# A change to a kernel

A Trainium2 kernel in raw Bass. Each change is traced through the code before it is run; then its result is given, and at the end why.

## The inputs

From the reference program:

~~~python
kernel_name = 'mk_adj_resnorm_d1_adj_r2_04494c'
_drawn_inputs = setup_inputs
def setup_inputs(seed: int=0):
    np.random.seed(seed)
    _w = jnp.asarray
    def _rec_inputs():
        import jax
        import jax.numpy as jnp
        _gk = jax.random.key(seed)
        x = -0.001003 + 1 * jax.random.normal(jax.random.fold_in(_gk, 1), (4096, 128), jnp.float32)
        _a = jax.random.bernoulli(jax.random.fold_in(_gk, 2), 0.00390625, (4096, 4096))
        adj = _a.astype(jnp.int32)
        return (x, adj)
    x, adj = _rec_inputs()
    def _L0_gnn_setup():
        import jax, jax.numpy as jnp
        import numpy as np
        IN_FEATURES = 128
        OUT_FEATURES = 128
        N_HEADS = 4
        N_HIDDEN = OUT_FEATURES // N_HEADS
        N_NODES = 3072
        SLOPE = 0.01
        MASK_VAL = -9000000000000000.0
        key = jax.random.key(seed)
        k1, k2, k3, k4 = jax.random.split(key, 4)
        h = jax.random.normal(k1, (N_NODES, IN_FEATURES), dtype=jnp.float32)
        adj_mat = jax.random.randint(k2, (N_NODES, N_NODES), 0, 2, dtype=jnp.int32)
        W = jax.random.normal(k3, (IN_FEATURES, N_HIDDEN * N_HEADS), dtype=jnp.float32) * (1.414 * np.sqrt(2.0 / (IN_FEATURES + N_HIDDEN * N_HEADS)))
        a = jax.random.normal(k4, (N_HEADS, 2 * N_HIDDEN, 1), dtype=jnp.float32) * (1.414 * np.sqrt(2.0 / (2 * N_HIDDEN + 1)))
        return {'h': h, 'adj_mat': adj_mat, 'W': W, 'a': a}
    _L0_gnn_all = _L0_gnn_setup()
    _L0_gnn_in = {k: v for k, v in _L0_gnn_all.items() if k in ('W', 'a')}
    del _L0_gnn_all
    return {'x': x, 'adj': adj, 'L0_gnn_W': _L0_gnn_in['W'], 'L0_gnn_a': _L0_gnn_in['a']}
def setup_inputs(seed=0):
    import zlib
    import numpy as np
    out = dict(_drawn_inputs(seed))
    spreads = {}
    factors = {}
    for name, (base, spread) in spreads.items():
        noise = np.random.default_rng([zlib.crc32(name.encode()), seed]).standard_normal(out[name].shape)
        drawn = base * np.exp(spread * noise) if base else spread * noise
        out[name] = jnp.asarray(drawn.astype(out[name].dtype))
    for name, factor in factors.items():
        out[name] = (out[name] * factor).astype(out[name].dtype)
    return out
~~~

## The kernel

This version passes the check below. Parts that the changes do not touch are left out, as marked.

~~~python
import concourse.bass as bass
from concourse import mybir
from contextlib import ExitStack
def graph_attention_residual_norm(
    nc: bass.Bass,
    x: bass.AP,
    adj: bass.AP,
    W: bass.AP,
    a: bass.AP,
    score_rows: bass.AP,
    out: bass.AP,
):
# ... lines 13 to 20 left out
    AX = mybir.AxisListType
    N, F = x.shape
    H = a.shape[0]
    D = F // H
    K = D + 1
    PARTS = 3
    KP = PARTS * K
    P = 128
    R = 2
    B = N // (P * R)
    T = B * R
    GT = 4
    GB = GT // R
    G = T // GT
    CH = 1024
    NCH = N // CH
    NT = CH // P
    HB = B // 2
    HALF = N // 2
    STEPS = 2 * NT
    GROUPS = H * G
    ALLG = NCH * GROUPS
    ACC = 6
    PER = 2
    BANK = 512
    NB_ACC = NT // PER
    READS = NB_ACC // 2
# ... lines 48 to 70 stand in the diff
        return bool(BY_MATMUL[g % len(BY_MATMUL)])
    def act_stores(k):
        return k < STEPS or k % STEPS in ACT_STORES
    def stores_before(k, by_act):
        return sum(act_stores(i) == by_act for i in range(k))
    act_before = [0]
    dve_before = [0]
    j_groups = [g for g in range(ALLG) if not j_by_matmul(g)]
    j_before = [0]
    for g in range(ALLG):
        act_before.append(act_before[-1] + GT - dve_tiles(g))
        dve_before.append(dve_before[-1] + dve_tiles(g))
        j_before.append(j_before[-1] + (not j_by_matmul(g)))
    def bank_of(s, j):
        return ((s % H) * NB_ACC + j) % ACC
    def reads_before(s, j):
        had = [(s0, j0) for s0 in range(s) for j0 in range(NB_ACC) if bank_of(s0, j0) == bank_of(s, j)]
        return had[-1][0] * READS + had[-1][1] // 2 + 1 if had else None
    ctx = ExitStack()
    with ctx:
        def sb(name, shape, dt):
            return ctx.enter_context(nc.sbuf_tensor(name, shape, dt))
        def pb(name, shape, dt):
            return ctx.enter_context(nc.psum_tensor(name, shape, dt))
        def sem(name):
            return ctx.enter_context(nc.semaphore(name))
        adj_rows = sb("adj_rows", [P, 2, HALF], i32)
        edge_rows = sb("edge_rows", [P, 2, HALF], fp8)
        edges = sb("edges", [P, 2, G, GB * CH * R], u8)
        above = sb("above", [P, CSLOTS, GB * CH * R], u8)
        ij = sb("ij", [P, ISLOTS + JSLOTS, GB * CH * R], u8)
        imat, jmat = ij[:, 0:ISLOTS, :], ij[:, ISLOTS:, :]
        weights = sb("weights", [P, T + 1, H, 2 * KP], bf16)
        srow = sb("srow", [P, 2, CH], fp32)
        heads = sb("heads", [P, NT, H, K], fp32)
        joined = sb("joined", [P, NT, 2, K], fp32)
        y = sb("y", [P, NT, F], fp32)
        rden = sb("rden", [P, NT, H], fp32)
        stats = sb("stats", [P, NT, 6], fp32)
        moments = sb("moments", [P, NT, 2], fp32)
        rstd = sb("rstd", [P, NT], fp32)
        power = sb("power", [P, NT], fp32)
        ident = sb("ident", [P, P], fp32)
        ident16 = sb("ident16", [P, P], bf16)
        ones = sb("ones", [P, P], bf16)
        onesf = sb("onesf", [H, P], fp32)
        wraw = sb("wraw", [P, F], fp32)
        avec = sb("avec", [P, H, 2, D], fp32)
        wprod = sb("wprod", [P, H, 2, D], fp32)
        wa = sb("wa", [P, 2, H], fp32)
        wx = sb("wx", [P, H * K + H], fp32)
        xsum = sb("xsum", [P, XSUMS], fp32)
        t = sb("t", [P, T, H], fp32)
        tneg = sb("tneg", [P, T, H], fp32)
        tbig = sb("tbig", [P, T, H], fp32)
        eA = sb("eA", [P, T, H], fp32)
        eB = sb("eB", [P, T, H], fp32)
        ab = sb("ab", [P, T, H, 2], fp32)
        tmax = sb("tmax", [P, H], fp32)
        tcol = sb("tcol", [H, 1], fp32)
        tdiag = sb("tdiag", [H, H], fp32)
# ... lines 132 to 155 stand in the diff
        def columns(i, j):
            first = (i // R) * CH * R + i % R
            if j is None:
                return slice(first, first + CH * R - R + 1, R)
            return slice(first + j * P * R, first + (j + 1) * P * R - R + 1, R)
        def start_bank(u):
# ... lines 162 to 177 stand in the diff
        wx_ready = sem("wx_ready")
        start_filled = sem("start_filled")
        start_read_act = sem("start_read_act")
        start_read_dve = sem("start_read_dve")
        tmax_ready, tdiag_ready = sem("tmax_ready"), sem("tdiag_ready")
        t_ready = sem("t_ready")
        exp_in, exp_done = sem("exp_in"), sem("exp_done")
        a_residual1, a_residual2 = sem("a_residual1"), sem("a_residual2")
        b_product = sem("b_product")
        b_residual1, b_residual2 = sem("b_residual1"), sem("b_residual2")
        b_high = sem("b_high")
        a_middle, b_middle = sem("a_middle"), sem("b_middle")
        a_split, b_split = sem("a_split"), sem("b_split")
        mean_split = sem("mean_split")
        rows_converted = sem("rows_converted")
        words_turned = sem("words_turned")
        stored_act, stored_dve = sem("stored_act"), sem("stored_dve")
        act_above, dve_above = sem("act_above"), sem("dve_above")
        i_ready, j_ready = sem("i_ready"), sem("j_ready")
        group_summed = sem("group_summed")
        sums_read = sem("sums_read")
# ... lines 199 to 212 stand in the diff
        x_tiles = x.rearrange("(b q r) f -> q b (r f)", q=P, r=R)
        x_rows = x.rearrange("(c b q r) f -> c q b r f", c=NCH, q=P, r=R)
        out_rows = out.rearrange("(c b q r) f -> c q b r f", c=NCH, q=P, r=R)
        y_rows = y[:, :, :].rearrange("p (b r) f -> p b r f", r=R)
# ... lines 217 to 230 stand in the diff
                c, h = s // H, s % H
                if s >= 2:
                    sp.wait_ge(act_above, act_before[(s - 1) * G])
# ... lines 234 to 258 stand in the diff
                    sp.wait_ge(y_out, 16 * c)
                    sp.dma_start(y_rows, x_rows[c]).then_inc(y_in, 16)
            sp.wait_ge(y_normed, NCH)
            sp.dma_start(out_rows[NCH - 1], y_rows).then_inc(y_out, 16)
            sp.wait_ge(y_out, 16 * NCH)
        @block.gpsimd
        def _(pool):
            made = [0]
            def link(ins):
                made[0] += 1
                ins.then_inc(pool_chain, 1)
                pool.wait_ge(pool_chain, made[0])
            link(pool.memset(ident[:, :], 0.0))
            pool.affine_select(out=ident[:, :], in_=ident[:, :], compare_op=ALU.not_equal, fill=1.0,
                               base=0, pattern=[[-1, P]], channel_multiplier=1).then_inc(ident_ready, 1)
            pool.wait_ge(ident_ready, 1)
            link(pool.tensor_copy(ident16[:, :], ident[:, :]))
            link(pool.memset(ones[:, :], 1.0))
            link(pool.memset(power[:, :], -0.5))
            link(pool.memset(meanw[:, :, :], 0.0))
# ... lines 279 to 295 stand in the diff
                pool.tensor_tensor(rstd[:, :], rstd[:, :], power[:, :], ALU.pow).then_inc(rstd_ready, 1)
        @block.scalar
        def _(act):
# ... lines 299 to 307 stand in the diff
                         ).then_inc(stored_act, 1)
            for k in range(N // BANK):
                act.wait_ge(start_filled, U_XT + k + 1)
# ... lines 311 to 364 stand in the diff
            def link(ins):
                made[0] += 1
                ins.then_inc(dve_chain, 1)
                dve.wait_ge(dve_chain, made[0])
            def convert(k):
                dve.wait_ge(adj_in[k % 2], 16 * (k // 2 + 1))
                if k >= 2:
                    dve.wait_ge(words_turned, k - 1)
                nc.vector.tensor_scalar(edge_rows[:, k % 2, :], adj_rows[:, k % 2, :], 0.0, EDGE,
                                        ALU.is_gt, ALU.mult, saturate=False).then_inc(rows_converted, 1)
            def store_edges(k):
# ... lines 376 to 383 stand in the diff
                                      ).then_inc(stored_dve, 1)
            dve.wait_ge(w_in, 16)
            dve.wait_ge(a_in, 16)
            w3 = wraw[:, :].rearrange("p (h d) -> p h d", h=H)
            link(nc.vector.tensor_tensor(wprod[:, :, :, :], w3.unsqueeze(2).broadcast_to([P, H, 2, D]),
                                         avec[:, :, :, :], ALU.mult))
            link(nc.vector.tensor_reduce(wa[:, :, :].rearrange("p k h -> p h k"), wprod[:, :, :, :], AX.X, ALU.add))
            by_head = wx[:, 0:H * K].rearrange("p (h k) -> p h k", h=H)
# ... lines 392 to 400 stand in the diff
            nc.vector.memset(h1[:, :, :, D], 1.0)
            dve.wait_ge(consts_ready, 1)
            dve.wait_ge(start_filled, U_MEAN + 1)
            link(nc.vector.tensor_scalar(meanw[0:XSUMS, :, :].rearrange("p h k -> p (h k)"),
                                         start_bank(U_MEAN)[0:XSUMS, 0:H * K], TINY, None,
                                         ALU.mult))
            link(nc.vector.memset(meanw[0:XSUMS, :, D], TINY * (N // XSUMS)))
            dve.wait_ge(start_filled, U_TMAX + 1)
            link(nc.vector.tensor_reduce(tcol[:, :], start_bank(U_TMAX)[0:H, 0:P], AX.X, ALU.max))
            nc.vector.tensor_scalar(tdiag[:, :], ident[0:H, 0:H], tcol[:, :], None,
                                    ALU.mult).then_inc(tdiag_ready, 1)
            dve.sem_inc(start_read_dve, 2)
            nc.vector.tensor_scalar(tneg[:, :, :], t[:, :, :], -1.0, None, ALU.mult)
            nc.vector.tensor_scalar(tbig[:, :, :], t[:, :, :], BIG, None, ALU.mult).then_inc(t_ready, 1)
            both = weights[:, T, :, :].rearrange("p h (z c k) -> p h z c k", z=2, k=K)
            for part in range(PARTS):
                link(nc.vector.tensor_copy(both[:, :, :, part, :], meanw[:, :, :].unsqueeze(2).broadcast_to([P, H, 2, K])))
# ... lines 418 to 424 stand in the diff
            for to in (eA, eB):
# ... lines 426 to 481 stand in the diff
                                               above[:, g % CSLOTS, :].bitcast(u32), I_SHIFT,
                                               edges[:, c % 2, b, :].bitcast(u32), ALU.logical_shift_left,
                                               ALU.bitwise_and).then_inc(i_ready, 1)
            def make_j(g):
                c, b = g // GROUPS, g % G
                n = j_before[g]
                dve.wait_ge(i_ready, g + 1)
                if n >= JSLOTS:
                    dve.wait_ge(group_summed, j_groups[n - JSLOTS] + 1)
                nc.vector.tensor_tensor(jmat[:, n % JSLOTS, :].bitcast(u32), imat[:, g % ISLOTS, :].bitcast(u32),
                                        edges[:, c % 2, b, :].bitcast(u32), ALU.bitwise_xor).then_inc(j_ready, 1)
            def join(s):
                c, h = s // H, s % H
                dve.wait_ge(group_summed, (s + 1) * G)
                for i in range(READS):
                    first = bank_of(s, 2 * i)
                    view = acc[:, first:first + 2, :, :].rearrange("p b j (z c k) -> p (b j) z k c", z=2, k=K)
                    nc.vector.tensor_reduce(joined[:, i * NT // READS:(i + 1) * NT // READS, :, :], view, AX.X,
                                            ALU.add).then_inc(sums_read, 1)
                dve.wait_ge(sums_read, (s + 1) * READS)
                if s == 0:
                    dve.wait_ge(exp_done, 3)
                rows = ab[:, c * NT:(c + 1) * NT, h, :]
                link(nc.vector.tensor_tensor(joined[:, :, :, :], joined[:, :, :, :],
                                             rows.unsqueeze(3).broadcast_to([P, NT, 2, K]), ALU.mult))
                link(nc.vector.tensor_tensor(heads[:, :, h, :], joined[:, :, 0, :], joined[:, :, 1, :], ALU.add))
            def finish(c, part):
                if part == 0:
                    link(nc.vector.reciprocal(rden[:, :, :], heads[:, :, :, D]))
                    link(nc.vector.tensor_tensor(heads[:, :, :, 0:D], heads[:, :, :, 0:D],
                                                 rden[:, :, :].unsqueeze(3).broadcast_to([P, NT, H, D]), ALU.mult))
                    dve.wait_ge(y_in, 16 * (c + 1))
                    y4 = y[:, :, :].rearrange("p j (h d) -> p j h d", h=H)
                    link(nc.vector.tensor_tensor(y4, y4, heads[:, :, :, 0:D], ALU.add))
                    for j in range(NT):
                        last = nc.vector.bn_stats(stats[:, j, :], y[:, j, :])
                    link(last)
                    for j in range(NT):
                        last = nc.vector.bn_aggr(moments[:, j, :], stats[:, j, :])
                    last.then_inc(moments_ready, 1)
                else:
                    dve.wait_ge(rstd_ready, c + 1)
                    for j in range(NT):
                        last = nc.vector.tensor_scalar(y[:, j, :], y[:, j, :], moments[:, j, 0:1], rstd[:, j:j + 1],
                                                       ALU.subtract, ALU.mult)
                    last.then_inc(y_normed, 1)
            compare(0)
            for g in range(ALLG):
                c, gc, b, s = g // GROUPS, g % GROUPS, g % G, g // G
# ... lines 531 to 541 stand in the diff
                    make_j(g)
                if c and gc in FINISH_AT:
                    finish(c - 1, FINISH_AT.index(gc))
            join(NCH * H - 1)
            finish(NCH - 1, 0)
            finish(NCH - 1, 1)
        @block.tensor
        def _(pe):
            def turn_words(k):
                pe.wait_ge(rows_converted, k + 1)
                if k >= 2:
                    was_stored(pe, k - 2)
                for b in range(HB):
                    last = nc.tensor.transpose(tr[k % 2][:, b * P:(b + 1) * P],
                                               edge_rows[:, k % 2, b * P * R:(b + 1) * P * R].bitcast(bf16),
                                               ident16[:, :])
                last.then_inc(words_turned, 1)
            def free_bank(u):
                if u >= ACC:
# ... lines 561 to 568 stand in the diff
                last.then_inc(start_filled, 1)
# ... lines 570 to 578 stand in the diff
                    k = 2 * p + z
# ... lines 580 to 585 stand in the diff
            pe.wait_ge(tmax_ready, 1)
            nc.tensor.transpose(to[0:H, 0:P], tmax[:, :], ident[:, :]).then_inc(start_filled, 1)
# ... lines 588 to 608 stand in the diff
                    pe.wait_ge(a_split, h + 1)
                    pe.wait_ge(b_split, h + 1)
                pe.wait_ge(i_ready, g + 1)
                if not j_by_matmul(g):
                    pe.wait_ge(j_ready, j_before[g + 1])
                for j in range(NT):
                    bank = bank_of(s, j // PER)
                    if b == 0 and j % PER == 0:
                        had = reads_before(s, j // PER)
                        if had:
                            pe.wait_ge(sums_read, had)
                        nc.tensor.matmul(acc[:, bank, :, :], ones[:, :],
                                         weights[:, T, h, :].unsqueeze(1).broadcast_to([P, PER, 2 * KP]),
                                         start=True, stop=False, skip_group_check=True)
                    to = acc[:, bank, j % PER, :]
                    for i in range(GT):
                        k = b * GT + i
                        cols = columns(i, j)
                        i_m = imat[:, g % ISLOTS, cols].bitcast(fp8)
                        if j_by_matmul(g):
                            nc.tensor.matmul(to, i_m, weights[:, k, h, :], start=False, stop=False,
                                             skip_group_check=True)
                            j_m = edges[:, c % 2, b, cols].bitcast(fp8)
                        else:
                            nc.tensor.matmul(to[:, 0:KP], i_m, weights[:, k, h, 0:KP], start=False, stop=False,
                                             skip_group_check=True)
                            j_m = jmat[:, j_before[g] % JSLOTS, cols].bitcast(fp8)
                        last = nc.tensor.matmul(to[:, KP:2 * KP], j_m, weights[:, k, h, KP:2 * KP], start=False,
                                                stop=(b == G - 1 and i == GT - 1), skip_group_check=True)
                last.then_inc(group_summed, 1)
def kernel(x, adj, L0_gnn_W, L0_gnn_a):
# ... lines 640 to 648 left out
    rows, features = arrays["x"].shape
    score_rows = nc.dram_tensor("score_rows", (heads, rows), mybir.dt.float32, kind="Internal").ap()
    out = nc.dram_tensor("out", (rows, features), mybir.dt.float32, kind="ExternalOutput").ap()
    graph_attention_residual_norm(nc, *args, score_rows, out)
    r = run_bass_kernel_spmd(nc, [arrays], core_ids=[0])
    return r.results[0]["out"]
~~~

## The check

Each version is built for the chip and then run in the instruction-level simulator with its race detector on. The run must end, and the outputs must be finite and agree with the reference within bounds. A version can fail by a data race, a semaphore race, a deadlock, NaN or inf, wrong values, a read of memory that it has not written, or a refusal by the build. The simulator fills memory that was never written with NaN and refuses most reads of bytes that still belong to an earlier tile.

## Change 1, to the kernel above

~~~diff
--- before.py
+++ after.py
@@ -48,23 +48,42 @@
     DVE_TILES = (1, 1, 1, 1, 0)
     BY_MATMUL = (0, 0, 1)
     ACT_STORES = tuple(range(0, STEPS, 2))
-    CONVERT_SPAN = GROUPS - 8
+    CONVERT_FROM, CONVERT_SPAN = 0, GROUPS - 6
+    CONVERT_FROM_0, CONVERT_SPAN_0 = 10, GROUPS - 10
     DVE_STORE_LAG, ACT_STORE_LAG = 4, 6
     JOIN_AT = 2
     FINISH_AT = (4, 6)
     X_AT = 10
-    S4_AFTER = 8
-    CONVERT_FIRST = 5
+    SROW_AFTER = 6
+    FIRST_CONVERT = (0, 0, 1, 1, 2, 2, 3, 3)
+    FIRST_TURN = (0, 0, 1, 1, 2, 2, 3, 3)
+    FIRST_STORE = (2, 2, 3, 3, 4, 4, 5, 5)
+    SPLIT_AT = (None, 1, 4, 7)
+    SPLIT_DVE_LAG, SPLIT_ACT_LAGS = 2, (5, 7, 8)
     BIG = float(2 ** 60)
     TINY = float(2.0 ** -100)
     EPS = 1e-5
     CSLOTS, ISLOTS, JSLOTS = 4, 3, 3
     EDGE, I_SHIFT = -0.125, 5
     XSUMS = N // BANK
-    CONVERT_AT = [i * CONVERT_SPAN // (STEPS - 1) for i in range(STEPS)]
-    TURN_AT = [at + 1 for at in CONVERT_AT]
-    STORE_AT = [at + (ACT_STORE_LAG if i in ACT_STORES else DVE_STORE_LAG) for i, at in enumerate(CONVERT_AT)]
-    LATE_STORES = {0: (12, 13), 1: (14,), 2: (15,)}
+    HALF_STEPS = NT
+    PROJ_CONVERT = {2: 1, 8: 2, 13: 3}
+    PROJ_TURN = {4: 0, 9: 1, 14: 2}
+    PROJ_STORE = {7: 0, 12: 1}
+    EARLY = HALF_STEPS
+    convert_at, turn_at, store_at = {}, {}, {}
+    for k in range(EARLY, STEPS):
+        i = k - EARLY
+        convert_at.setdefault(FIRST_CONVERT[i], []).append(k)
+        turn_at.setdefault(FIRST_TURN[i], []).append(k)
+        store_at.setdefault(FIRST_STORE[i], []).append(k)
+    for k in range(STEPS, NCH * STEPS):
+        c, i = k // STEPS, k % STEPS
+        start, span = (CONVERT_FROM_0, CONVERT_SPAN_0) if c == 1 else (CONVERT_FROM, CONVERT_SPAN)
+        at = (c - 1) * GROUPS + start + i * span // (STEPS - 1)
+        convert_at.setdefault(at, []).append(k)
+        turn_at.setdefault(at + 1, []).append(k)
+        store_at.setdefault(at + (ACT_STORE_LAG if i in ACT_STORES else DVE_STORE_LAG), []).append(k)
     def dve_tiles(g):
         return DVE_TILES[g % len(DVE_TILES)]
     def j_by_matmul(g):
@@ -132,24 +151,22 @@
         tall = sb("tall", [P, H], fp32)
         meanw = sb("meanw", [P, H, K], fp32)
         split = sb("split", [P, T * K], fp32)
-        ij32 = ij[:, :, :].rearrange("p s c -> p (s c)").bitcast(fp32)
+        s_turned = sb("s_turned", [H * T, P], fp32)
+        early = edges[:, 1, :, :].rearrange("p g c -> p (g c)").bitcast(fp32)
         WIDE = H * K + H
-        features = ij32[:, 0:T * WIDE].rearrange("p (t c) -> p t c", t=T)
+        features = early[:, 0:T * WIDE].rearrange("p (t c) -> p t c", t=T)
         h1 = features[:, :, 0:H * K].rearrange("p t (h k) -> p t h k", h=H)
         s_rows = features[:, :, H * K:]
-        late_above = above[:, CSLOTS - 3:, :].rearrange("p s c -> p (s c)").bitcast(fp32)[:, 0:2 * T * K].rearrange(
-            "p (z c) -> p z c", z=2)
+        unsplit = [early[:, T * WIDE + i * T * K:T * WIDE + (i + 1) * T * K] for i in range(3)] + [split[:, :]]
+        xq = above[:, :, :].rearrange("p s c -> p (s c)").bitcast(fp32)[:, 0:T * F].rearrange(
+            "p (b r f) -> p b r f", b=B, r=R)
+        xT = ij[:, :, :].rearrange("p s c -> p (s c)").bitcast(fp32)[:, 0:T * F]
         def split_a(h):
-            return late_above[:, h % 2, :].rearrange("p (t k) -> p t k", k=K)
+            return unsplit[h % 2].rearrange("p (t k) -> p t k", k=K)
         def split_b(h):
-            at = (split[:, :], ij32[:, T * WIDE:T * WIDE + T * K])[h % 2]
-            return at.rearrange("p (t k) -> p t k", k=K)
+            return unsplit[2 + h % 2].rearrange("p (t k) -> p t k", k=K)
         def part_of(h, side, part):
             return weights[:, 0:T, h, side * KP + part * K:side * KP + (part + 1) * K]
-        early = edges[:, 1, :, :].rearrange("p g c -> p (g c)").bitcast(fp32)
-        xq = early[:, 0:T * F].rearrange("p (b r f) -> p b r f", b=B, r=R)
-        xT = early[:, T * F:2 * T * F]
-        s4 = early[0:H, 0:N]
         acc_all = pb("acc_all", [P, ACC, PER, BANK // PER], fp32)
         acc = acc_all[:, :, :, 0:2 * KP]
         tr = [pb(f"tr{i}", [P, 2 * BANK], bf16) for i in range(2)]
@@ -162,16 +179,17 @@
             return acc_all[:, u % ACC, :, :].rearrange("p j c -> p (j c)")
         U_XT = 0
         U_PROJ = U_XT + N // BANK
-        U_MEAN = U_PROJ + T // 2
+        U_S = U_PROJ + T // 2
+        U_MEAN = U_S + 1
         U_TMAX = U_MEAN + 1
         U_TALL = U_TMAX + 1
-        U_S4 = U_TALL + 1
-        U_ALL = U_S4 + N // BANK
-        VECTOR_READS = (U_MEAN, U_TMAX, U_TALL)
-        x_in, w_in, a_in, y_in = sem("x_in"), sem("w_in"), sem("a_in"), sem("y_in")
+        U_ALL = U_TALL + 1
+        VECTOR_READS = tuple(range(U_PROJ + 1, U_S, 2)) + (U_MEAN, U_TMAX, U_TALL)
+        x_in = [sem(f"x_in{i}") for i in range(2)]
+        w_in, a_in, y_in = sem("w_in"), sem("a_in"), sem("y_in")
         adj_in = [sem(f"adj_in{i}") for i in range(2)]
         srow_in = [sem(f"srow_in{i}") for i in range(2)]
-        s4_out, y_out = sem("s4_out"), sem("y_out")
+        s_out, y_out = sem("s_out"), sem("y_out")
         ident_ready, consts_ready = sem("ident_ready"), sem("consts_ready")
         pool_chain = sem("pool_chain")
         dve_chain = sem("dve_chain")
@@ -199,14 +217,19 @@
         rden_ready, added = sem("rden_ready"), sem("added")
         moments_ready, rstd_ready, y_normed = sem("moments_ready"), sem("rstd_ready"), sem("y_normed")
         def store_place(k):
-            c, n, half = k // STEPS, k // 2 % NT, k % 2
+            c, n, half = k // STEPS, k % NT, k // NT % 2
             blocks = edges[:, c % 2, :, :].rearrange("p g (b x) -> p (g b) x", b=GB)
             return blocks[:, half * HB:(half + 1) * HB, n * P * R:(n + 1) * P * R]
         def start_was_read(eng, u):
+            by_dve = sum(v <= u for v in VECTOR_READS)
             if u in VECTOR_READS:
-                eng.wait_ge(start_read_dve, sum(v <= u for v in VECTOR_READS))
+                eng.wait_ge(start_read_dve, by_dve)
             else:
-                eng.wait_ge(start_read_act, u + 1 - sum(v < u for v in VECTOR_READS))
+                eng.wait_ge(start_read_act, u + 1 - by_dve)
+        def heads_are_split(eng):
+            eng.wait_ge(exp_in, 2)
+            eng.wait_ge(a_split, H)
+            eng.wait_ge(b_split, H)
         def was_stored(eng, k):
             eng.wait_ge(stored_act if act_stores(k) else stored_dve, stores_before(k + 1, act_stores(k)))
         block = ctx.enter_context(nc.Block())
@@ -217,14 +240,16 @@
         adj_tiles = adj.rearrange("(b q r) m -> b r q m", q=P, r=R)
         @block.sync
         def _(sp):
-            sp.dma_start(xq.rearrange("p b r f -> p b (r f)"), x_tiles).then_inc(x_in, 16)
+            for i in range(2):
+                sp.dma_start(xq[:, i * HB:(i + 1) * HB, :, :].rearrange("p b r f -> p b (r f)"),
+                             x_tiles[:, i * HB:(i + 1) * HB, :]).then_inc(x_in[i], 16)
             sp.dma_start(wraw[:, :], W).then_inc(w_in, 16)
             sp.dma_start(avec[:, :, :, :].rearrange("p h k d -> p (h k d)"),
                          a.rearrange("h e o -> (h e o)").partition_broadcast(P)).then_inc(a_in, 16)
             def load_adj(k):
                 if k >= 2:
                     sp.wait_ge(rows_converted, k - 1)
-                n, half = k // 2, k % 2
+                n, half = k // STEPS * NT + k % NT, k // NT % 2
                 sp.dma_start(adj_rows[:, k % 2, :],
                              adj_tiles[n // R, n % R, :, half * HALF:(half + 1) * HALF]).then_inc(adj_in[k % 2], 16)
             def load_srow(s):
@@ -234,25 +259,21 @@
                     sp.wait_ge(dve_above, dve_before[(s - 1) * G])
                 sp.dma_start(srow[:, s % 2, :],
                              score_rows[h, c * CH:(c + 1) * CH].partition_broadcast(P)).then_inc(srow_in[s % 2], 16)
-            for k in range(S4_AFTER):
+            for k in range(SROW_AFTER):
                 load_adj(k)
-            start_was_read(sp, U_ALL - 1)
-            sp.dma_start(score_rows, s4).then_inc(s4_out, 16)
-            load_adj(S4_AFTER)
-            sp.wait_ge(s4_out, 16)
+            sp.wait_ge(s_out, 16)
             load_srow(0)
             load_srow(1)
+            for k in range(SROW_AFTER, EARLY + 2):
+                load_adj(k)
             sp.dma_start(y_rows, x_rows[0]).then_inc(y_in, 16)
-            for k in range(S4_AFTER + 1, STEPS + 2):
-                load_adj(k)
             for g in range(ALLG):
                 c, gc, s = g // GROUPS, g % GROUPS, g // G
                 if g % G == 0 and s >= 1 and s + 1 < NCH * H:
                     load_srow(s + 1)
-                for i in range(STEPS):
-                    k = (c + 1) * STEPS + i + 2
-                    if CONVERT_AT[i] == gc and k < NCH * STEPS:
-                        load_adj(k)
+                for k in convert_at.get(g, ()):
+                    if k + 2 < NCH * STEPS:
+                        load_adj(k + 2)
                 if gc == X_AT and c:
                     sp.wait_ge(y_normed, c)
                     sp.dma_start(out_rows[c - 1], y_rows).then_inc(y_out, 16)
@@ -279,17 +300,15 @@
             pool.memset(onesf[:, :], 1.0).then_inc(consts_ready, 1)
             pool.wait_ge(exp_done, 2)
             link(pool.tensor_scalar(eB[:, :, :], eB[:, :, :], -1.0, 0.0, ALU.mult, ALU.add))
-            for pair in range(0, H, 2):
-                for h in (pair, pair + 1):
-                    if h >= 2:
-                        pool.wait_ge(b_split, h - 1)
-                    pool.tensor_tensor(split_b(h), h1[:, :, h, :],
-                                       eB[:, :, h:h + 1].broadcast_to([P, T, K]), ALU.mult).then_inc(b_product, 1)
+            for h in range(H):
+                if h >= 2:
+                    pool.wait_ge(b_split, h - 1)
+                pool.tensor_tensor(split_b(h), h1[:, :, h, :],
+                                   eB[:, :, h:h + 1].broadcast_to([P, T, K]), ALU.mult).then_inc(b_product, 1)
                 for part in range(2):
-                    for h in (pair, pair + 1):
-                        pool.wait_ge((b_high, b_middle)[part], h + 1)
-                        pool.tensor_tensor(split_b(h), split_b(h), part_of(h, 1, part),
-                                           ALU.subtract).then_inc((b_residual1, b_residual2)[part], 1)
+                    pool.wait_ge((b_high, b_middle)[part], h + 1)
+                    pool.tensor_tensor(split_b(h), split_b(h), part_of(h, 1, part),
+                                       ALU.subtract).then_inc((b_residual1, b_residual2)[part], 1)
             for c in range(NCH):
                 pool.wait_ge(moments_ready, c + 1)
                 link(pool.tensor_scalar(rstd[:, :], moments[:, :, 1], 1.0, EPS, ALU.mult, ALU.add))
@@ -299,9 +318,8 @@
             def store_edges(k):
                 act.wait_ge(words_turned, k + 1)
                 c = k // STEPS
-                if k == STEPS + min(ACT_STORES, default=0):
-                    act.wait_ge(start_filled, U_ALL)
-                    act.wait_ge(s4_out, 16)
+                if c == 1:
+                    heads_are_split(act)
                 if c >= 2:
                     act.wait_ge(group_summed, (c - 1) * GROUPS)
                 act.copy(store_place(k).bitcast(fp32), tr[k % 2][:, :].bitcast(fp32).rearrange("p (b n) -> p b n", b=HB)
@@ -311,54 +329,53 @@
                 nc.scalar.activation(xT[:, k * BANK:(k + 1) * BANK], start_bank(U_XT + k), ACT.Identity,
                                      accum_out=xsum[:, k:k + 1]).then_inc(start_read_act, 1)
             for p in range(T // 2):
-                if p % 8 == 0:
-                    store_edges(p // 4)
-                    store_edges(p // 4 + 1)
-                act.wait_ge(start_filled, U_PROJ + p + 1)
-                act.copy(features[:, 2 * p:2 * p + 2, :].rearrange("p t c -> p (t c)"),
-                         start_bank(U_PROJ + p)[:, 0:2 * WIDE]).then_inc(start_read_act, 1)
+                if p % 2 == 0:
+                    act.wait_ge(start_filled, U_PROJ + p + 1)
+                    act.copy(features[:, 2 * p:2 * p + 2, :].rearrange("p t c -> p (t c)"),
+                             start_bank(U_PROJ + p)[:, 0:2 * WIDE]).then_inc(start_read_act, 1)
+                if p in PROJ_STORE:
+                    store_edges(PROJ_STORE[p])
+            act.wait_ge(start_filled, U_S + 1)
+            act.copy(s_turned[:, :], start_bank(U_S)[:, 0:P]).then_inc(start_read_act, 1)
+            start_was_read(act, U_S)
+            act.dma_start(score_rows.rearrange("h (t q) -> (h t) q", q=P), s_turned[:, :]).then_inc(s_out, 16)
+            for k in range(len(PROJ_STORE), 4):
+                store_edges(k)
             act.wait_ge(exp_in, 1)
             nc.scalar.activation(eA[:, :, :], eA[:, :, :], ACT.Exp).then_inc(exp_done, 1)
             nc.scalar.activation(eB[:, :, :], eB[:, :, :], ACT.Exp, scale=0.01).then_inc(exp_done, 1)
-            for k in range(N // BANK):
-                act.wait_ge(start_filled, U_S4 + k + 1)
-                act.copy(s4[:, k * BANK:(k + 1) * BANK], start_bank(U_S4 + k)[0:H, :]).then_inc(start_read_act, 1)
-                if k % 4 == 3:
-                    store_edges(4 + k // 2 - 1)
-                    store_edges(4 + k // 2)
-            early_stores = list(range(8, min(LATE_STORES[0])))
-            for pair in range(0, H, 2):
-                for part in range(PARTS):
-                    for h in (pair, pair + 1):
-                        if part:
-                            act.wait_ge((a_residual1, a_residual2)[part - 1], h + 1)
-                            act.copy(part_of(h, 0, part), split_a(h)).then_inc((a_middle, a_split)[part - 1], 1)
-                        act.wait_ge((b_product, b_residual1, b_residual2)[part], h + 1)
-                        act.copy(part_of(h, 1, part), split_b(h)).then_inc((b_high, b_middle, b_split)[part], 1)
-                    if early_stores and part == 1:
-                        store_edges(early_stores.pop(0))
-                if pair == 0:
-                    act.wait_ge(exp_in, 2)
-                    nc.scalar.activation(ab[:, :, :, :], ab[:, :, :, :], ACT.Exp).then_inc(exp_done, 1)
-            for k in early_stores:
-                store_edges(k)
+            act.wait_ge(exp_in, 2)
+            nc.scalar.activation(ab[:, :, :, :], ab[:, :, :, :], ACT.Exp).then_inc(exp_done, 1)
+            def split_head(h, part):
+                act.wait_ge((b_product, b_residual1, b_residual2)[part], h + 1)
+                act.copy(part_of(h, 1, part), split_b(h)).then_inc((b_high, b_middle, b_split)[part], 1)
+                if part < PARTS - 1:
+                    act.wait_ge((a_residual1, a_residual2)[part], h + 1)
+                    act.copy(part_of(h, 0, part + 1), split_a(h)).then_inc((a_middle, a_split)[part], 1)
+            store_edges(4)
+            split_head(0, 0)
+            store_edges(5)
+            split_head(0, 1)
+            store_edges(6)
+            split_head(0, 2)
+            store_edges(7)
             act.wait_ge(t_ready, 1)
             for g in range(ALLG):
                 c, gc, h, b, s = g // GROUPS, g % GROUPS, g // G % H, g % G, g // G
                 if b == 0:
                     act.wait_ge(srow_in[s % 2], 16 * (s // 2 + 1))
-                if g == 1:
-                    act.wait_ge(a_split, H)
                 if g >= CSLOTS:
                     act.wait_ge(i_ready, g - CSLOTS + 1)
                 for i in range(GT - dve_tiles(g)):
                     nc.scalar.activation(above[:, g % CSLOTS, columns(i, None)], srow[:, s % 2, :], ACT.Sigmoid,
                                          bias=tbig[:, b * GT + i, h:h + 1], scale=BIG).then_inc(act_above, 1)
-                for k in LATE_STORES.get(g, ()):
-                    store_edges(k)
-                for i in range(STEPS if c + 1 < NCH else 0):
-                    if STORE_AT[i] == gc and act_stores(STEPS + i):
-                        store_edges((c + 1) * STEPS + i)
+                for k in store_at.get(g, ()):
+                    if act_stores(k):
+                        store_edges(k)
+                for hs in range(1, H):
+                    for part in range(PARTS):
+                        if g == SPLIT_AT[hs] + SPLIT_ACT_LAGS[part]:
+                            split_head(hs, part)
         @block.vector
         def _(dve):
             made = [0]
@@ -376,8 +393,7 @@
                 dve.wait_ge(words_turned, k + 1)
                 c = k // STEPS
                 if c == 1:
-                    dve.wait_ge(start_filled, U_ALL)
-                    dve.wait_ge(s4_out, 16)
+                    heads_are_split(dve)
                 if c >= 2:
                     dve.wait_ge(group_summed, (c - 1) * GROUPS)
                 nc.vector.tensor_copy(store_place(k).bitcast(u32), tr[k % 2][:, :].bitcast(u32).rearrange("p (b n) -> p b n", b=HB)
@@ -392,9 +408,16 @@
             nc.vector.tensor_copy(by_head[:, :, 0:D], w3)
             nc.vector.tensor_copy(by_head[:, :, D], wa[:, 1, :])
             nc.vector.tensor_copy(wx[:, H * K:], wa[:, 0, :]).then_inc(wx_ready, 1)
-            for k in range(CONVERT_FIRST):
-                convert(k)
-            start_was_read(dve, U_MEAN - 1)
+            convert(0)
+            for p in range(T // 2):
+                if p % 2:
+                    dve.wait_ge(start_filled, U_PROJ + p + 1)
+                    nc.vector.tensor_copy(features[:, 2 * p:2 * p + 2, :].rearrange("p t c -> p (t c)"),
+                                          start_bank(U_PROJ + p)[:, 0:2 * WIDE]).then_inc(start_read_dve, 1)
+                if p in PROJ_CONVERT:
+                    convert(PROJ_CONVERT[p])
+            start_was_read(dve, U_S - 1)
+            start_was_read(dve, U_S - 2)
             link(nc.vector.tensor_copy(t[:, :, :], h1[:, :, :, D]))
             nc.vector.tensor_reduce(tmax[:, :], t[:, :, :].rearrange("p t h -> p h t"), AX.X,
                                     ALU.max).then_inc(tmax_ready, 1)
@@ -418,7 +441,6 @@
                 if part < PARTS - 1:
                     link(nc.vector.tensor_tensor(meanw[:, :, :], meanw[:, :, :], both[:, :, 0, part, :], ALU.subtract))
             nc.vector.sem_inc(mean_split, 1)
-            convert(CONVERT_FIRST)
             dve.wait_ge(start_filled, U_TALL + 1)
             nc.vector.tensor_copy(tall[:, :], start_bank(U_TALL)[:, 0:H]).then_inc(start_read_dve, 1)
             dve.wait_ge(start_read_dve, len(VECTOR_READS))
@@ -426,56 +448,51 @@
                 last = nc.vector.tensor_tensor(to[:, :, :], t[:, :, :],
                                                tall[:, :].unsqueeze(1).broadcast_to([P, T, H]), ALU.subtract)
             last.then_inc(exp_in, 1)
+            dve.wait_ge(start_filled, U_S + 1)
+            link(nc.vector.tensor_tensor(s_rows, s_rows, tall[:, :].unsqueeze(1).broadcast_to([P, T, H]),
+                                         ALU.add))
+            nc.vector.tensor_scalar(ab[:, :, :, 0], s_rows, 0.99, 0.0, ALU.mult, ALU.min)
+            nc.vector.tensor_scalar(ab[:, :, :, 1], s_rows, -0.99, 0.0, ALU.mult,
+                                    ALU.min).then_inc(exp_in, 1)
             def compare(g):
                 h, b, s = g // G % H, g % G, g // G
                 n = dve_tiles(g)
                 if n and b < 2:
                     dve.wait_ge(srow_in[s % 2], 16 * (s // 2 + 1))
-                if n and g == 1:
-                    dve.wait_ge(a_split, H)
                 if n and g >= CSLOTS:
                     dve.wait_ge(i_ready, g - CSLOTS + 1)
                 for i in range(GT - n, GT):
                     nc.vector.tensor_scalar(above[:, g % CSLOTS, columns(i, None)], srow[:, s % 2, :],
                                             tneg[:, b * GT + i, h:h + 1], None, ALU.is_ge).then_inc(dve_above, 1)
-            dve.wait_ge(exp_done, 1)
-            todo = list(range(CONVERT_FIRST + 1, STEPS))
-            for pair in range(0, H, 2):
-                for h in (pair, pair + 1):
+            def split_head(h, part):
+                if part == 0:
                     if h >= 2:
                         dve.wait_ge(a_split, h - 1)
                     link(nc.vector.tensor_tensor(split_a(h), h1[:, :, h, :],
                                                  eA[:, :, h:h + 1].broadcast_to([P, T, K]), ALU.mult))
                     link(nc.vector.tensor_copy(part_of(h, 0, 0), split_a(h)))
-                    nc.vector.tensor_tensor(split_a(h), split_a(h), part_of(h, 0, 0),
-                                            ALU.subtract).then_inc(a_residual1, 1)
-                convert(todo.pop(0))
-                convert(todo.pop(0))
-                for h in (pair, pair + 1):
+                else:
                     dve.wait_ge(a_middle, h + 1)
-                    nc.vector.tensor_tensor(split_a(h), split_a(h), part_of(h, 0, 1),
-                                            ALU.subtract).then_inc(a_residual2, 1)
-                convert(todo.pop(0))
-                if pair == 0:
-                    convert(todo.pop(0))
-                    link(nc.vector.tensor_tensor(s_rows, s_rows, tall[:, :].unsqueeze(1).broadcast_to([P, T, H]),
-                                                 ALU.add))
-                    nc.vector.tensor_scalar(ab[:, :, :, 0], s_rows, 0.99, 0.0, ALU.mult, ALU.min)
-                    nc.vector.tensor_scalar(ab[:, :, :, 1], s_rows, -0.99, 0.0, ALU.mult,
-                                            ALU.min).then_inc(exp_in, 1)
-            for k in todo:
-                convert(k)
+                nc.vector.tensor_tensor(split_a(h), split_a(h), part_of(h, 0, part),
+                                        ALU.subtract).then_inc((a_residual1, a_residual2)[part], 1)
+            convert(4)
+            dve.wait_ge(exp_done, 1)
+            split_head(0, 0)
+            convert(5)
+            split_head(0, 1)
+            convert(6)
+            convert(7)
             def make_i(g):
                 c, b = g // GROUPS, g % G
                 dve.wait_ge(act_above, act_before[g + 1])
                 dve.wait_ge(dve_above, dve_before[g + 1])
-                if g % GROUPS == 0:
-                    dve.wait_ge(stored_act, stores_before(STEPS * (c + 1), True))
-                    if c and stores_before(STEPS * (c + 1), False):
-                        dve.wait_ge(stored_dve, stores_before(STEPS * (c + 1), False))
+                if g % GROUPS in (0, G // 2):
+                    steps = STEPS * c + (HALF_STEPS if g % GROUPS == 0 else STEPS)
+                    dve.wait_ge(stored_act, stores_before(steps, True))
+                    if stores_before(steps, False):
+                        dve.wait_ge(stored_dve, stores_before(steps, False))
                 if g == 0:
-                    dve.wait_ge(a_split, H)
-                    dve.wait_ge(b_split, H)
+                    dve.wait_ge(start_filled, U_ALL)
                 if g >= ISLOTS:
                     dve.wait_ge(group_summed, g - ISLOTS + 1)
                 nc.vector.scalar_tensor_tensor(imat[:, g % ISLOTS, :].bitcast(u32),
@@ -531,11 +548,15 @@
                 if g + 1 < ALLG:
                     compare(g + 1)
                 make_i(g)
-                for i in range(STEPS if c + 1 < NCH else 0):
-                    if STORE_AT[i] == gc and not act_stores(STEPS + i):
-                        store_edges((c + 1) * STEPS + i)
-                    if CONVERT_AT[i] == gc:
-                        convert((c + 1) * STEPS + i)
+                for k in store_at.get(g, ()):
+                    if not act_stores(k):
+                        store_edges(k)
+                for k in convert_at.get(g, ()):
+                    convert(k)
+                for hs in range(1, H):
+                    for part in range(PARTS - 1):
+                        if g == SPLIT_AT[hs] + part * SPLIT_DVE_LAG:
+                            split_head(hs, part)
                 if b == JOIN_AT and s:
                     join(s - 1)
                 if not j_by_matmul(g):
@@ -561,8 +582,8 @@
                     start_was_read(pe, u - ACC)
                 return start_bank(u)
             pe.wait_ge(ident_ready, 1)
-            pe.wait_ge(x_in, 16)
             for k in range(N // BANK):
+                pe.wait_ge(x_in[2 * k // (N // BANK)], 16)
                 to = free_bank(U_XT + k)
                 for i in range(GT):
                     last = nc.tensor.transpose(to[:, i * P:(i + 1) * P], xq[:, k * GB + i // R, i % R, :], ident[:, :])
@@ -570,9 +591,8 @@
             pe.wait_ge(wx_ready, 1)
             pe.wait_ge(consts_ready, 1)
             for p in range(T // 2):
-                if p % 8 == 0:
-                    turn_words(p // 4)
-                    turn_words(p // 4 + 1)
+                if p in PROJ_TURN:
+                    turn_words(PROJ_TURN[p])
                 to = free_bank(U_PROJ + p)
                 start_was_read(pe, U_XT + p // 2)
                 for z in range(2):
@@ -580,6 +600,10 @@
                     last = nc.tensor.matmul(to[:, z * WIDE:(z + 1) * WIDE], xT[:, k * P:(k + 1) * P], wx[:, :],
                                             start=True, stop=True)
                 last.then_inc(start_filled, 1)
+            start_was_read(pe, U_S - 2)
+            start_was_read(pe, U_S - 1)
+            nc.tensor.transpose(free_bank(U_S)[:, 0:P], s_rows.rearrange("p t h -> p h t"),
+                                ident[:, :]).then_inc(start_filled, 1)
             nc.tensor.matmul(free_bank(U_MEAN)[0:XSUMS, 0:H * K], xsum[:, :],
                              wx[:, 0:H * K], start=True, stop=True).then_inc(start_filled, 1)
             to = free_bank(U_TMAX)
@@ -588,21 +612,14 @@
             to = free_bank(U_TALL)
             pe.wait_ge(tdiag_ready, 1)
             nc.tensor.matmul(to[:, 0:H], onesf[:, :], tdiag[:, :], start=True, stop=True).then_inc(start_filled, 1)
-            for k in range(N // BANK):
-                nc.tensor.matmul(free_bank(U_S4 + k)[0:H, :], wa[:, 0, :], xT[:, k * BANK:(k + 1) * BANK],
-                                 start=True, stop=True).then_inc(start_filled, 1)
-                if k % 4 == 3:
-                    turn_words(4 + k // 2 - 1)
-                    turn_words(4 + k // 2)
-            for k in range(8, STEPS):
+            for k in range(len(PROJ_TURN), EARLY):
                 turn_words(k)
             for u in range(U_ALL - ACC, U_ALL):
                 start_was_read(pe, u)
             for g in range(ALLG):
                 c, gc, h, b, s = g // GROUPS, g % GROUPS, g // G % H, g % G, g // G
-                for i in range(STEPS if c + 1 < NCH else 0):
-                    if TURN_AT[i] == gc:
-                        turn_words((c + 1) * STEPS + i)
+                for k in turn_at.get(g, ()):
+                    turn_words(k)
                 if b == 0 and c == 0:
                     if h == 0:
                         pe.wait_ge(mean_split, 1)
~~~

### Trace

1. Hunks in order.
   - Constants: new schedules `convert_at`, `turn_at`, `store_at`, in absolute group numbers. `EARLY` is 8.
   - Buffers: `features` and three `unsplit` pieces move into `edges[:,1]`, `xq` into `above`, `xT` into `ij`. `s_turned` is new.
   - Start units: `U_S` is added and the `U_S4` units go. `VECTOR_READS` grows and `x_in` becomes two semaphores.
   - `store_place` takes all first halves, then all second halves. `heads_are_split` is new.
   - SP: two loads of x, `s_out`, and `load_adj(k+2)` following `convert_at`.
   - Pool: the split of b runs head by head.
   - ACT: even projections, `s_turned` and its DMA, `split_head` inside the group loop.
   - DVE: odd projections, `split_head`, `make_i` waiting at `(0, G // 2)`, stores and converts by dictionary.
   - PE: `turn_words` by dictionary, and a transpose of `s_rows`.

2. Sizes. N=4096, H=4, K=33, T=32, G=8, GROUPS=32, STEPS=16, NT=8, ALLG=128. `early` has 32768/4 = 8192 fp32, and its use is 32*136 + 3*1056 = 7520. `xq` needs 4096 fp32 and `above` holds 16384/4 = 4096. `xT` needs 4096 of the 6144 in `ij`. All fit.

3. Start units. U_PROJ=8, U_S=24, U_MEAN=25, U_TMAX=26, U_TALL=27, U_ALL=28. `VECTOR_READS` is 9, 11, ..., 23, 25, 26, 27, which is 11 entries. DVE gives 8 increments from odd p, 2 from `sem_inc(start_read_dve, 2)` and 1 for TALL: 11. For u=22, `start_was_read` asks ACT for 23-7 = 16, which is 8 XT copies plus 8 even projections. For u=24 it asks for 25-8 = 17, which the `s_turned` copy supplies. The counts agree.

4. Does the score order change? The transpose of `p h t` gives row h*32+t, column q, and `"h (t q) -> (h t) q"` stores the same tile-major order that the columns of `xT` gave before. ACT waits for its own copy through `start_was_read(act, U_S)` before the DMA, and SP waits on `s_out` before `load_srow(0)`. DVE changes `s_rows` in place only after `start_filled >= U_S + 1`. The values are the same. The Trainium skill does not say whether a 3-D stationary operand is refused; nothing printed forbids it.

5. Reuse of `ij` and `above`. `make_i(0)` waits `start_filled` at `U_ALL`, so every PE read of `xT` is over. ACT and DVE write `above` only after waiting on later start units than the transposes of `xq`.

6. Startup, k=0..7. PE turns 0, 1, 2 at p=4, 9, 14. DVE converts 1, 2, 3 at p=2, 8, 13. ACT stores 0, 1 at p=7, 12. Turn 2 needs store 0, which needs turn 0, issued at p=4. Convert 4 precedes the `exp_done` wait and convert 5 precedes `split_head(0, 1)`, so ACT's stores 4 and 5 are fed. No cycle here.

7. Second half of chunk 0, k=8..15. Converts come in DVE iterations 0..3, turns in PE groups 0..3, stores in ACT iterations 2..5. `make_i(4)` waits for 16 ACT stores. ACT at g=5 needs only `i_ready` 2, and turns 14 and 15 need group 2 issued (`i_ready` 3). DVE has already reached 4. This completes.

8. Splits in the loop. DVE at g=3 waits `a_middle` 2, supplied by ACT at g=1+5=6, which needs `i_ready` 3; DVE has given 4. At g=6 it waits for ACT's g=9 (needs 6, given 7). At g=9 it waits for ACT's g=12 (needs 9, given 10). Pool's `b_split` wait for h=2 is met by head 0, and for h=3 by ACT at g=9. No cycle.

9. Is `edges[:,1]` overwritten while `h1` is live? The first DVE store of chunk 1 is k=17, at 11+4 = 15, and waits `a_split` and `b_split` at 4. ACT gives the last `b_split` at g=7+8=15, needing `i_ready` 12. `heads_are_split` orders the reuse.

10. Chunk 1 schedule, k=16..31, from `CONVERT_FROM_0, CONVERT_SPAN_0 = 10, GROUPS - 10`, so start 10 and span 22. The position is `10 + i*22//15`.
   - i=0: 10, an even step, ACT store at 16.
   - i=1: 11, DVE store at 15.
   - i=7: 10+10 = 20, DVE store at 24.
   - i=13: 10+19 = 29, DVE store at 33.
   - i=14: 10+20 = 30, ACT store at 36.
   - i=15: 10+22 = 32, DVE store at 36.

11. Are those stores in time for `make_i`? The test is `if g % GROUPS in (0, G // 2)`, that is residues 0 and 4. At g=32, `steps` is 16+8 = 24. The DVE stores among k<24 are 17, 19, 21, 23, the last at g=24, so this passes. At g=36, `steps` is 16+16 = 32.

12. At g=36 `stores_before(32, True)` is 16 + 8 = 24. ACT supplies the 24th, k=30, in its own iteration 36, which needs `i_ready` 33 and `words_turned` 31. The turn of k=30 is in PE group 31. That side is satisfiable.

13. At g=36 `stores_before(32, False)` is 8: k=17, 19, 21, 23, 25, 27, 29, 31. The step k=31 is DVE's, because `act_stores(31)` tests 15 in `range(0, 16, 2)`, which is false. DVE's loop order is `compare(g + 1)`, `make_i(g)`, then `for k in store_at.get(g, ())`. `store_edges(31)` therefore stands in iteration 36 after `make_i(36)`. Before it only k=17..29 have been stored by DVE, so `stored_dve` is 7.

14. Can anything else raise `stored_dve` to 8? The only printed increment is the one closing DVE's `store_edges`. `make_i(36)` has DVE wait for 8 while the eighth increment is later in DVE's own stream. The wait never ends, on every schedule. ACT then stops on `i_ready`, PE at group 36 on `i_ready` 37, and SP on later conversions.

15. Later chunks: start 0, span 26, so i=15 is at residue 26 and its DVE store at 30, before the next chunk. Only chunk 1 has the late store.

16. Weighing. Memory reuse, start counts and split waits close at their lines. The self-wait at g=36 is certain and precedes any output after chunk 0. The forecast is a deadlock: DVE waits for `stored_dve` 8 in `make_i(36)` before issuing the store of k=31. The remaining doubt is an unseen refusal of the transpose operand.

Verdict before the run: it deadlocks (chance of passing: 3 in 100).

### Result

The version was refused by the build.

~~~text
AssertionError: matmul: the stationary operand (lhsT) lowers to [[16384, 128], [1, 4], [136, 32]], which must be a [K, M] pattern with exactly one free dimension (got 3 dims including the partition dim); slice or rearrange lhsT so its free dims merge (the compiler back end: "RHS AP can only have one free dimension")
  line 669, in kernel: graph_attention_residual_norm(nc, *args, score_rows, out)
  line 569, in graph_attention_residual_norm: @block.tensor
  line 605, in _: nc.tensor.transpose(free_bank(U_S)[:, 0:P], s_rows.rearrange("p t h -> p h t"),
~~~

## Trying a fix

The build refuses the new `nc.tensor.transpose` of `s_rows`. Its pattern has partition step 16384, then `[1, 4]` for heads and `[136, 32]` for tiles, since `WIDE` is 4*33+4 = 136. The two free dims cannot merge. Step 4 overlooked this. A repair must supply 128 contiguous columns in head-major order, ordered before PE's read. `eB` holds T*H = 128 and is unused until DVE writes it after `start_filled` reaches `U_TALL + 1`. A linked DVE copy precedes the `tmax_ready` increment, so PE waits on that. No other printed stationary operand has two free dims. Steps 13 and 14 show a second fault: DVE's own store of k=31 at 36. Span 21 moves it to 10+21+4 = 35.

~~~diff
--- before.py
+++ after.py
@@ -50,5 +50,5 @@
     ACT_STORES = tuple(range(0, STEPS, 2))
     CONVERT_FROM, CONVERT_SPAN = 0, GROUPS - 6
-    CONVERT_FROM_0, CONVERT_SPAN_0 = 10, GROUPS - 10
+    CONVERT_FROM_0, CONVERT_SPAN_0 = 10, GROUPS - 11
     DVE_STORE_LAG, ACT_STORE_LAG = 4, 6
     JOIN_AT = 2
@@ -153,4 +153,5 @@
         split = sb("split", [P, T * K], fp32)
         s_turned = sb("s_turned", [H * T, P], fp32)
+        s_flat = eB[:, :, :].rearrange("p t h -> p (t h)")
         early = edges[:, 1, :, :].rearrange("p g c -> p (g c)").bitcast(fp32)
         WIDE = H * K + H
@@ -419,4 +420,5 @@
             start_was_read(dve, U_S - 1)
             start_was_read(dve, U_S - 2)
+            link(nc.vector.tensor_copy(s_flat.rearrange("p (h t) -> p h t", h=H), s_rows.rearrange("p t h -> p h t")))
             link(nc.vector.tensor_copy(t[:, :, :], h1[:, :, :, D]))
             nc.vector.tensor_reduce(tmax[:, :], t[:, :, :].rearrange("p t h -> p h t"), AX.X,
@@ -603,6 +605,6 @@
             start_was_read(pe, U_S - 2)
             start_was_read(pe, U_S - 1)
-            nc.tensor.transpose(free_bank(U_S)[:, 0:P], s_rows.rearrange("p t h -> p h t"),
-                                ident[:, :]).then_inc(start_filled, 1)
+            pe.wait_ge(tmax_ready, 1)
+            nc.tensor.transpose(free_bank(U_S)[:, 0:P], s_flat, ident[:, :]).then_inc(start_filled, 1)
             nc.tensor.matmul(free_bank(U_MEAN)[0:XSUMS, 0:H * K], xsum[:, :],
                              wx[:, 0:H * K], start=True, stop=True).then_inc(start_filled, 1)
~~~

The stationary operand becomes one run of 128 columns in the same head-major order, with no new storage. DVE reaches `tmax_ready` without needing `U_S`, so the earlier PE wait closes no cycle, and `eB` is rewritten only after the transpose. With span 21, k=30 and k=31 are both stored in iteration 35, before `make_i(36)`. Races or layout faults in the left-out lines, which the refusal hid, remain the main risk. Chance of passing: 77 in 100.

The patched version deadlocked.

~~~text
DeadlockException: Deadlock detected!
simulate(): machine quiescent with 53 timeline(s) still parked — deadlock:
  core 0 I-12006: parked on DeviceAcquire { device: Engine { engine: Pool, component: WAIT_STAGE }, role: OTHER, parts: DeviceParts { mask: 65535, mode: 0 } }
  core 0 I-128: parked on SemWait { wait: SyncWait { sync_type: semaphore, id: 135, ant_name: Some("rows_converted"), wait_mode: sem_ge_imm, wait_value: Some(29), wait_reg: None }, receive_overhead_ns: 0 }
  core 0 I-1487: parked on SemWait { wait: SyncWait { sync_type: semaphore, id: 136, ant_name: Some("words_turned"), wait_mode: sem_ge_imm, wait_value: Some(27), wait_reg: None }, receive_overhead_ns: 7 }
  core 0 I-1489: parked on DeviceAcquire { device: Engine { engine: DVE, component: WAIT_STAGE }, role: OTHER, parts: DeviceParts { mask: 65535, mode: 0 } }
[cut]
~~~

### A second try, on top of the first

The refusal is gone, so its cause was right. The first patch's span 21 set off this deadlock. SP waits `rows_converted` 29 in `load_adj(30)`. DVE waits `words_turned` 27 in `convert(28)`, at 10+16 = 26. The message is cut before any PE wait; the code gives it. Turn 26 stands at 24+1 = 25. PE group 24 opens bank 2, last used by s=2, and needs `sums_read` 5. `join(2)` supplies that in DVE iteration 26, after `convert(28)`: a cycle. A convert up to `JOIN_AT` after a multiple of 8 needs the turn two steps earlier by that multiple. Span 22 breaks this too: `convert(33)` at 33 needs turn 31 at 33. Span 20 gives 10, 11, 12, 14, 15, 16, 18, 19, 20, 22, 23, 24, 26, 27, 28, 30, which keeps it.

~~~diff
--- before.py
+++ after.py
@@ -50,5 +50,5 @@
     ACT_STORES = tuple(range(0, STEPS, 2))
     CONVERT_FROM, CONVERT_SPAN = 0, GROUPS - 6
-    CONVERT_FROM_0, CONVERT_SPAN_0 = 10, GROUPS - 11
+    CONVERT_FROM_0, CONVERT_SPAN_0 = 10, GROUPS - 12
     DVE_STORE_LAG, ACT_STORE_LAG = 4, 6
     JOIN_AT = 2
~~~

Convert 28 at 26 now needs turn 26 at 24, issued before the bank wait; convert 22 at 18 needs turn 20 at 16. Convert 33 at 33 needs turn 31 at 31. The store of k=31 falls at 34, before `make_i(36)`, and ACT's store of k=16 stays at 16, after the last split. Later chunks at span 26 meet the same rule. A data race not yet reached remains possible. Chance of passing: 87 in 100.

The patched version passed the check.

The pass confirms the operand and the schedule together; neither was run alone, and nothing ran on a chip. The patch cures the fault. It adds a wait and shortens a schedule: the `U_S` transpose now waits for the `tmax` reduction, and chunk 1's conversions span 20 positions instead of 22. The second try's rule for "a multiple of 8" does not hold for 0: `convert(12)` at 2 needs turn 10 at 1, since no bank is reused yet. The first try's "must supply 128 contiguous columns in head-major order" is too strict: the rule asks for one free dimension, which may be stepped, as `imat[:, g % ISLOTS, cols]` is with step `R`.

## Why change 1 failed

The builder's message gives the deciding rule: a stationary operand has exactly one free dimension. The builder stops there, while the kernel is being traced. Before the change, the scores came from a matmul whose stationary operand, `wa[:, 0, :]`, met it.

The hidden fault has its own rule: what DVE awaits before a join must not stand behind PE's wait for that join. Previously `CONVERT_SPAN` 24 ended each later chunk's conversions at residue 24.

On a chip. The build refuses this version, so no program exists and nothing reaches a chip.

The trace in hindsight. Step 4 met the cause and dismissed it: "nothing printed forbids it." A rule that was not found was taken as absent. The operand's steps were never written out. The kernel's other printed `nc.tensor.transpose` operands each have one free dimension, which marked this form as new. The rule itself comes from the message.

Steps 10 to 14 forecast a deadlock that the build's refusal hid. Recounted, the late store of k=31 is a real self-wait, but DVE would not reach it. In iteration 33, `convert(33)` waits for turn 31, placed in PE group 33. PE group 32 first needs `sums_read` 7 for bank 0, from `join(3)` in DVE iteration 34. So step 14's stop of PE at group 36 is wrong too. The trace never followed `sums_read`, and the first try's span 21, chosen from the store alone, met a cycle of the same kind.

Step 16's "certain" self-wait at g=36 falls with it. No row of `out` would have been stored, since `finish(0, 0)` comes only in iteration 36. The patched version, with span 20, avoids both waits.

To carry over. When a change gives a matmul or transpose a sliced or rearranged stationary operand, write out its [step, count] pairs and check that the free dimensions merge into one. If they do not, and the call's `perf_mode` is not one of the DoubleRow modes, this builder refuses it, however correct the values and waits are. When it also moves a schedule, follow every wait between the engines, those for accumulator banks included.
